# Starting credits on the semaphores whose first wait was for zero, with matching offsets in the wait arithmetic and the final wait

A Trainium2 kernel in raw Bass, reviewed for correctness before it was run.

## The reference

~~~python
import numpy as np
import jax
import jax.numpy as jnp
def _softmax(x, axis=-1):
    return jax.nn.softmax(x, axis=axis)
def _gelu(x):
    return jax.nn.gelu(x, approximate=True)
def _silu(x):
    return jax.nn.silu(x)
def _sigmoid(x):
    return jax.nn.sigmoid(x)
def _layernorm(x, axis=-1, eps=1e-05):
    m = jnp.mean(x, axis=axis, keepdims=True)
    v = jnp.var(x, axis=axis, keepdims=True)
    return (x - m) / jnp.sqrt(v + eps)
def _scatter_add(tgt, idx, src, axis=0):
    return tgt.at[idx].add(src)
def _segment_sum(src, seg, n):
    return jax.ops.segment_sum(src, seg, n)
kernel_name = 'mk_seq_postln_d1_jaxref_r8_73ab13'
def setup_inputs(seed: int=0):
    np.random.seed(seed)
    _w = jnp.asarray
    def _L0_attn_setup():
        import jax, jax.numpy as jnp
        import numpy as np
        HIDDEN = 256
        KEY = 256
        EPS = 1e-05
        key = jax.random.key(seed)
        k1, k2, k3 = jax.random.split(key, 3)
        B, S = (4, 256)
        x = jax.random.normal(k1, (B, S, HIDDEN), dtype=jnp.float32)
        bq = 1.0 / np.sqrt(HIDDEN)
        qkv = jax.random.uniform(k2, (HIDDEN, KEY * 3), minval=-bq, maxval=bq, dtype=jnp.float32)
        bo = 1.0 / np.sqrt(KEY)
        o_proj = jax.random.uniform(k3, (KEY, HIDDEN), minval=-bo, maxval=bo, dtype=jnp.float32)
        gamma = jnp.ones((HIDDEN,), dtype=jnp.float32)
        beta = jnp.zeros((HIDDEN,), dtype=jnp.float32)
        return {'x': x, 'qkv': qkv, 'o_proj': o_proj, 'gamma': gamma, 'beta': beta}
    _L0_attn_in = _L0_attn_setup()
    def _L0_ffn_setup():
        import jax, jax.numpy as jnp
        import numpy as np
        import math
        B, S, D = (2, 256, 256)
        H, HD = (16, 128)
        E, I = (4, 256)
        TOP_K = 2
        ROPE_THETA = 10000.0
        def _layernorm(x, w, b):
            mu = jnp.mean(x, axis=-1, keepdims=True)
            var = jnp.mean(jnp.square(x - mu), axis=-1, keepdims=True)
            return (x - mu) * jax.lax.rsqrt(var + 1e-05) * w + b
        def _rotate_half(x):
            x1, x2 = jnp.split(x, 2, axis=-1)
            return jnp.concatenate((-x2, x1), axis=-1)
        def _attention(h, wq, bq, wk, bk, wv, bv, wo, bo):
            b, s, _ = h.shape
            q = (h @ wq + bq).reshape(b, s, H, HD).transpose(0, 2, 1, 3)
            k = (h @ wk + bk).reshape(b, s, H, HD).transpose(0, 2, 1, 3)
            v = (h @ wv + bv).reshape(b, s, H, HD).transpose(0, 2, 1, 3)
            inv_freq = 1.0 / ROPE_THETA ** (jnp.arange(0, HD, 2, dtype=jnp.float32) / HD)
            freqs = jnp.arange(s, dtype=jnp.float32)[:, None] * inv_freq[None, :]
            emb = jnp.concatenate((freqs, freqs), axis=-1)
            cos = jnp.cos(emb)[None, None]
            sin = jnp.sin(emb)[None, None]
            q = q * cos + _rotate_half(q) * sin
            k = k * cos + _rotate_half(k) * sin
            scores = jnp.einsum('bhqd,bhkd->bhqk', q, k) / math.sqrt(HD)
            causal = jnp.tril(jnp.ones((s, s), bool))
            scores = jnp.where(causal[None, None], scores, jnp.finfo(jnp.float32).min)
            probs = jax.nn.softmax(scores.astype(jnp.float32), axis=-1).astype(q.dtype)
            out = jnp.einsum('bhqk,bhkd->bhqd', probs, v)
            out = out.transpose(0, 2, 1, 3).reshape(b, s, H * HD)
            return out @ wo + bo
        def _moe(h, w_gate, we1, be1, we2, be2):
            b, s, d = h.shape
            x = h.reshape(-1, d)
            t = x.shape[0]
            raw = jax.nn.softmax(x @ w_gate, axis=-1)
            top_vals, top_idx = jax.lax.top_k(raw, TOP_K)
            w = jax.nn.softmax(top_vals, axis=-1)
            comb = jnp.zeros((t, E), x.dtype).at[jnp.arange(t)[:, None], top_idx].add(w)
            hmid = jax.nn.gelu(jnp.einsum('td,edi->tei', x, we1) + be1[None], approximate=False)
            eout = jnp.einsum('tei,eid->ted', hmid, we2) + be2[None]
            out = jnp.einsum('te,ted->td', comb, eout)
            return out.reshape(b, s, d)
        key = jax.random.key(seed)
        ks = jax.random.split(key, 20)
        s = 0.02
        p = {'hidden_states': jax.random.normal(ks[0], (B, S, D), jnp.float32), 'wq': jax.random.normal(ks[1], (D, H * HD), jnp.float32) * s, 'bq': jnp.zeros((H * HD,), jnp.float32), 'wk': jax.random.normal(ks[2], (D, H * HD), jnp.float32) * s, 'bk': jnp.zeros((H * HD,), jnp.float32), 'wv': jax.random.normal(ks[3], (D, H * HD), jnp.float32) * s, 'bv': jnp.zeros((H * HD,), jnp.float32), 'wo': jax.random.normal(ks[4], (H * HD, D), jnp.float32) * s, 'bo': jnp.zeros((D,), jnp.float32), 'ln1_w': jnp.ones((D,), jnp.float32), 'ln1_b': jnp.zeros((D,), jnp.float32), 'ln2_w': jnp.ones((D,), jnp.float32), 'ln2_b': jnp.zeros((D,), jnp.float32), 'w_gate': jax.random.normal(ks[5], (D, E), jnp.float32) * s, 'we1': jax.random.normal(ks[6], (E, D, I), jnp.float32) * s, 'be1': jnp.zeros((E, I), jnp.float32), 'we2': jax.random.normal(ks[7], (E, I, D), jnp.float32) * s, 'be2': jnp.zeros((E, D), jnp.float32)}
        return p
    _L0_ffn_in = _L0_ffn_setup()
    _d = {'L0_attn_x': _L0_attn_in['x'], 'L0_attn_qkv': _L0_attn_in['qkv'], 'L0_attn_o_proj': _L0_attn_in['o_proj'], 'L0_attn_gamma': _L0_attn_in['gamma'], 'L0_attn_beta': _L0_attn_in['beta'], 'L0_ffn_wq': _L0_ffn_in['wq'], 'L0_ffn_bq': _L0_ffn_in['bq'], 'L0_ffn_wk': _L0_ffn_in['wk'], 'L0_ffn_bk': _L0_ffn_in['bk'], 'L0_ffn_wv': _L0_ffn_in['wv'], 'L0_ffn_bv': _L0_ffn_in['bv'], 'L0_ffn_wo': _L0_ffn_in['wo'], 'L0_ffn_bo': _L0_ffn_in['bo'], 'L0_ffn_ln1_w': _L0_ffn_in['ln1_w'], 'L0_ffn_ln1_b': _L0_ffn_in['ln1_b'], 'L0_ffn_ln2_w': _L0_ffn_in['ln2_w'], 'L0_ffn_ln2_b': _L0_ffn_in['ln2_b'], 'L0_ffn_w_gate': _L0_ffn_in['w_gate'], 'L0_ffn_we1': _L0_ffn_in['we1'], 'L0_ffn_be1': _L0_ffn_in['be1'], 'L0_ffn_we2': _L0_ffn_in['we2'], 'L0_ffn_be2': _L0_ffn_in['be2']}
    _x0 = _d['L0_attn_x']
    _d['L0_attn_x'] = jax.random.normal(jax.random.fold_in(jax.random.key(seed), 1), (2, 1024, 256), dtype=_x0.dtype)
    del _x0
    return _d
def reference(L0_attn_x, L0_attn_qkv, L0_attn_o_proj, L0_attn_gamma, L0_attn_beta, L0_ffn_wq, L0_ffn_bq, L0_ffn_wk, L0_ffn_bk, L0_ffn_wv, L0_ffn_bv, L0_ffn_wo, L0_ffn_bo, L0_ffn_ln1_w, L0_ffn_ln1_b, L0_ffn_ln2_w, L0_ffn_ln2_b, L0_ffn_w_gate, L0_ffn_we1, L0_ffn_be1, L0_ffn_we2, L0_ffn_be2):
    def _L0_attn_ref(x, qkv, o_proj, gamma, beta):
        import jax, jax.numpy as jnp
        import numpy as np
        HIDDEN = 256
        KEY = 256
        EPS = 1e-05
        residual = x
        mu = jnp.mean(x, axis=-1, keepdims=True)
        var = jnp.mean((x - mu) ** 2, axis=-1, keepdims=True)
        x_norm = (x - mu) / jnp.sqrt(var + EPS) * gamma + beta
        q = x_norm @ qkv[:, :KEY]
        k = x_norm @ qkv[:, KEY:2 * KEY]
        v = x_norm @ qkv[:, 2 * KEY:]
        scale = 1.0 / jnp.sqrt(jnp.float32(KEY))
        scores = jnp.einsum('bsk,btk->bst', q, k) * scale
        S_len = x.shape[1]
        causal = jnp.tril(jnp.ones((S_len, S_len), dtype=bool))
        scores = jnp.where(causal[None], scores, -jnp.inf)
        attn = jax.nn.softmax(scores, axis=-1)
        out = attn @ v
        out = out @ o_proj
        return out + residual
    def _L0_ffn_ref(hidden_states, wq, bq, wk, bk, wv, bv, wo, bo, ln1_w, ln1_b, ln2_w, ln2_b, w_gate, we1, be1, we2, be2):
        import jax, jax.numpy as jnp
        import numpy as np
        import math
        B, S, D = (2, 256, 256)
        H, HD = (16, 128)
        E, I = (4, 256)
        TOP_K = 2
        ROPE_THETA = 10000.0
        def _layernorm(x, w, b):
            mu = jnp.mean(x, axis=-1, keepdims=True)
            var = jnp.mean(jnp.square(x - mu), axis=-1, keepdims=True)
            return (x - mu) * jax.lax.rsqrt(var + 1e-05) * w + b
        def _rotate_half(x):
            x1, x2 = jnp.split(x, 2, axis=-1)
            return jnp.concatenate((-x2, x1), axis=-1)
        def _attention(h, wq, bq, wk, bk, wv, bv, wo, bo):
            b, s, _ = h.shape
            q = (h @ wq + bq).reshape(b, s, H, HD).transpose(0, 2, 1, 3)
            k = (h @ wk + bk).reshape(b, s, H, HD).transpose(0, 2, 1, 3)
            v = (h @ wv + bv).reshape(b, s, H, HD).transpose(0, 2, 1, 3)
            inv_freq = 1.0 / ROPE_THETA ** (jnp.arange(0, HD, 2, dtype=jnp.float32) / HD)
            freqs = jnp.arange(s, dtype=jnp.float32)[:, None] * inv_freq[None, :]
            emb = jnp.concatenate((freqs, freqs), axis=-1)
            cos = jnp.cos(emb)[None, None]
            sin = jnp.sin(emb)[None, None]
            q = q * cos + _rotate_half(q) * sin
            k = k * cos + _rotate_half(k) * sin
            scores = jnp.einsum('bhqd,bhkd->bhqk', q, k) / math.sqrt(HD)
            causal = jnp.tril(jnp.ones((s, s), bool))
            scores = jnp.where(causal[None, None], scores, jnp.finfo(jnp.float32).min)
            probs = jax.nn.softmax(scores.astype(jnp.float32), axis=-1).astype(q.dtype)
            out = jnp.einsum('bhqk,bhkd->bhqd', probs, v)
            out = out.transpose(0, 2, 1, 3).reshape(b, s, H * HD)
            return out @ wo + bo
        def _moe(h, w_gate, we1, be1, we2, be2):
            b, s, d = h.shape
            x = h.reshape(-1, d)
            t = x.shape[0]
            raw = jax.nn.softmax(x @ w_gate, axis=-1)
            top_vals, top_idx = jax.lax.top_k(raw, TOP_K)
            w = jax.nn.softmax(top_vals, axis=-1)
            comb = jnp.zeros((t, E), x.dtype).at[jnp.arange(t)[:, None], top_idx].add(w)
            hmid = jax.nn.gelu(jnp.einsum('td,edi->tei', x, we1) + be1[None], approximate=False)
            eout = jnp.einsum('tei,eid->ted', hmid, we2) + be2[None]
            out = jnp.einsum('te,ted->td', comb, eout)
            return out.reshape(b, s, d)
        a = _attention(_layernorm(hidden_states, ln1_w, ln1_b), wq, bq, wk, bk, wv, bv, wo, bo)
        h = hidden_states + a
        m = _moe(_layernorm(h, ln2_w, ln2_b), w_gate, we1, be1, we2, be2)
        return h + m
    x = L0_attn_x
    x = _layernorm(x + _L0_attn_ref(x, L0_attn_qkv, L0_attn_o_proj, L0_attn_gamma, L0_attn_beta), axis=-1)
    x = _layernorm(x + _L0_ffn_ref(x, L0_ffn_wq, L0_ffn_bq, L0_ffn_wk, L0_ffn_bk, L0_ffn_wv, L0_ffn_bv, L0_ffn_wo, L0_ffn_bo, L0_ffn_ln1_w, L0_ffn_ln1_b, L0_ffn_ln2_w, L0_ffn_ln2_b, L0_ffn_w_gate, L0_ffn_we1, L0_ffn_be1, L0_ffn_we2, L0_ffn_be2), axis=-1)
    return x
_drawn_inputs = setup_inputs
def setup_inputs(seed=0):
    import zlib
    import numpy as np
    out = dict(_drawn_inputs(seed))
    spreads = {'L0_attn_gamma': (1.0, 0.6),
     'L0_attn_beta': (0.0, 0.542),
     'L0_ffn_bq': (0.0, 0.8),
     'L0_ffn_bk': (0.0, 0.8),
     'L0_ffn_bv': (0.0, 0.1),
     'L0_ffn_bo': (0.0, 0.1),
     'L0_ffn_ln1_w': (1.0, 0.6),
     'L0_ffn_ln1_b': (0.0, 0.531),
     'L0_ffn_ln2_w': (1.0, 0.6),
     'L0_ffn_ln2_b': (0.0, 0.8),
     'L0_ffn_be1': (0.0, 0.8),
     'L0_ffn_be2': (0.0, 0.284)}
    factors = {'L0_ffn_wq': 8.0, 'L0_ffn_wk': 8.0, 'L0_ffn_wv': 2.768, 'L0_ffn_we1': 2.771}
    for name, (base, spread) in spreads.items():
        noise = np.random.default_rng([zlib.crc32(name.encode()), seed]).standard_normal(out[name].shape)
        drawn = base * np.exp(spread * noise) if base else spread * noise
        out[name] = jnp.asarray(drawn.astype(out[name].dtype))
    for name, factor in factors.items():
        out[name] = (out[name] * factor).astype(out[name].dtype)
    return out
~~~

## The kernel before

This version passed the check below.

Parts that the change does not touch are left out, as marked.

~~~python
from contextlib import ExitStack
import numpy as np
import concourse.bass as bass
from concourse import mybir
F32 = mybir.dt.float32
F32R = mybir.dt.float32r
BF16 = mybir.dt.bfloat16
ALU = mybir.AluOpType
ACT = mybir.ActivationFunctionType
AX = mybir.AxisListType
P = 128
BATCH, T, D = 2, 1024, 256
NT = T // P
KD = D // P
HEADS, HD = 16, 128
PAIRS = HEADS // 2
EXPERTS, INNER = 4, 256
EPS = 1e-5
CH = 512
NC = T // CH
TC = CH // P
MASKED = -1e30
S1_SCALE = 1.0 / 16.0
HEAD_SCALE = float(1.0 / np.sqrt(HD))
THETA = 10000.0
SECTIONS = ("S1", "PRO", "BODY", "LAST", "POST")
TG0 = [0, 1, 2, 3, 4, 6, 8, 10]
TG = [[i + 1] if i < 4 else [4, i - 3] for i in range(NT)]
NTG = 12
KEYS = [[(0, 256)], [(0, 256)], [(0, 384)], [(0, 512)],
        [(0, 512), (512, 256)], [(0, 512), (512, 256)], [(0, 512), (512, 384)], [(0, 512), (512, 512)]]
QK = [("qk", h, n) for h in range(2) for n in range(4)]
def _att(h, v):
    pv = lambda c: [("pv", x, c) for x in ((0, 1) if h is None else (h,))]
    wo = lambda c: [("wo", h, c, g) for g in range(2)]
    return pv(0) + wo(0) + [("v", x) for x in v[:1]] + pv(1) + [("v", x) for x in v[1:]] + wo(1)
SHARED = {
    "S1": QK + [("v", g) for g in range(4)] + _att(None, []),
    "PRO": QK[:4] + [("v", g) for g in range(4)],
    "BODY": QK[4:] + _att(0, [0, 1]) + QK[:4] + _att(1, [2, 3]),
    "LAST": QK[4:] + _att(0, []) + _att(1, []),
    "POST": [("mid", n) for n in range(2 * 2 * EXPERTS)],
}
class Count:
    def __init__(self, sem, s1=0, pro=0, body=0, last=0, post=0, step=1):
        self.sem, self.body, self.step = sem, body, step
        n = dict(zip(SECTIONS, (s1, pro, body * (PAIRS - 1), last, post)))
        self.first = {s: sum(n[x] for x in SECTIONS[:k]) for k, s in enumerate(SECTIONS)}
        self.batch = sum(n.values())
class Where:
    def __init__(self, eng, b, section, it=0):
        self.eng, self.b, self.section, self.it, self.known = eng, b, section, it, {}
    def wait(self, count, n):
        key = (count.batch * count.step, count.body * count.step)
        if key not in self.known:
            turns = self.it * key[1] if self.section == "BODY" else 0
            self.known[key] = self.eng.snap(self.b * key[0] + turns)
        self.eng.wait_ge(count.sem, self.known[key] + (count.first[self.section] + n + 1) * count.step)
    def place(self, use):
        return SHARED[self.section].index(use)
def build(nc, A):
    with ExitStack() as ctx:
        def sb(name, shape, dt=F32):
            return ctx.enter_context(nc.sbuf_tensor(name, shape, dt))
        def counted(name, **n):
            return Count(ctx.enter_context(nc.semaphore(name)), **n)
        def sem(name):
            return ctx.enter_context(nc.semaphore(name))
        ps_s = ctx.enter_context(nc.psum_tensor("ps_s", [P, 4, 512], F32))
        ps_t = ctx.enter_context(nc.psum_tensor("ps_t", [P, 2, 512], F32))
        ps_m = ctx.enter_context(nc.psum_tensor("ps_m", [P, 2, 512], F32))
        ident = sb("ident", [P, P])
        ident_bf = sb("ident_bf", [P, P], BF16)
        mask = sb("mask", [P, P])
        mask_bf = sb("mask_bf", [P, P], BF16)
        minus_half = sb("minus_half", [P, NT])
# ... lines 77 to 137 left out
        e21 = sb("e21", [P, NT, 1])
        comb = sb("comb", [P, NT, EXPERTS])
        const_ld = sem("const_ld")
        const_done = sem("const_done")
        x_ld = counted("x_ld", s1=2, step=16)
        norm_step = counted("norm_step", s1=3, pro=6, post=6)
        norm_rstd = counted("norm_rstd", s1=1, pro=2, post=2)
        norm_rows = counted("norm_rows", s1=8, pro=16, post=16)
        norm_T = counted("norm_T", s1=4, pro=4, post=4)
        norm_f = counted("norm_f", s1=4, pro=4, post=4)
        norm_hi = counted("norm_hi", s1=4, pro=4, post=4)
        norm_lo = counted("norm_lo", s1=4, pro=4, post=4)
        added = counted("added", pro=2, post=1)
        qk_ld = [counted("qkA_ld", s1=2, pro=4, body=4, step=16),
                 counted("qkB_ld", s1=2, pro=4, body=4, step=16)]
        v_ld = counted("v_ld", s1=1, pro=2, body=2, step=16)
        wo_ld = [counted("woA_ld", s1=1, pro=1, body=1, step=16),
                 counted("woB_ld", s1=1, body=1, last=1, step=16)]
        qk_w = [counted("qkA_w", s1=2, pro=2, body=2), counted("qkB_w", s1=2, pro=2, body=2)]
        v_w = counted("v_w", s1=2, pro=2, body=2)
        wo_w = [counted("woA_w", s1=2, pro=2, body=2), counted("woB_w", s1=2, body=2, last=2)]
        qk_mm = counted("qk_mm", s1=8, pro=4, body=8, last=4)
        s1_hi = counted("s1_hi", s1=8)
        s1_lo = counted("s1_lo", s1=8)
        qb_done = counted("qb_done", pro=4, body=8, last=4)
        swapped = [counted("swap_even", pro=4, body=8, last=4, step=16),
                   counted("swap_odd", pro=4, body=8, last=4, step=16)]
        rot_done = counted("rot_done", pro=4, body=8, last=4)
        cos_done = counted("cos_done", pro=4, body=8, last=4)
        rope_done = counted("rope_done", pro=4, body=8, last=4)
        qk_hi_done = counted("qk_hi_done", pro=4, body=8, last=4)
        qk_lo_done = counted("qk_lo_done", pro=4, body=8, last=4)
        v_mm = counted("v_mm", s1=4, pro=4, body=4)
        v_staged = counted("v_staged", s1=4, pro=4, body=4)
        v_split = [counted("vA_split", s1=8, pro=8, body=8), counted("vB_split", s1=8, body=8, last=8)]
        s_mm = counted("s_mm", s1=8, body=16, last=16)
        max_done = counted("max_done", s1=8, body=16, last=16)
        exp_done = counted("exp_done", s1=8, body=16, last=16)
        t_mm = counted("t_mm", s1=12, body=24, last=24)
        t_hi = counted("t_hi", s1=12, body=24, last=24)
        t_lo = counted("t_lo", s1=12, body=24, last=24)
        pv_mm = counted("pv_mm", s1=4, body=4, last=4)
        o_hi = counted("o_hi", s1=4, body=4, last=4)
        o_lo = counted("o_lo", s1=4, body=4, last=4)
        rinv_done = counted("rinv_done", s1=2, body=4, last=4)
        wo_mm = counted("wo_mm", s1=4, body=8, last=8)
        acc_done = counted("acc_done", s1=4, body=8, last=8)
        we_ld = counted("we_ld", last=1, post=1, step=16)
        we_hi = counted("we_hi", last=1, post=1)
        we_lo = counted("we_lo", last=1, post=1)
        be2_ld = counted("be2_ld", post=1, step=16)
        gate_mm = counted("gate_mm", post=1)
        gate_in = counted("gate_in", post=2)
        gate_exp = counted("gate_exp", post=2)
        GATE_LINKS = 23
        gate_link = counted("gate_link", post=GATE_LINKS)
        mid_mm = counted("mid_mm", post=16)
        gelu_done = counted("gelu_done", post=16)
        mid_hi = counted("mid_hi", post=16)
        mid_lo = counted("mid_lo", post=16)
        out_mm = counted("out_mm", post=16)
        mixed = counted("mixed", post=16)
        bias2 = counted("bias2", post=8)
        stored = counted("stored", post=1, step=16)
        block = ctx.enter_context(nc.Block())
        SETUP_DMAS = 11
        @block.sync
        def _(sp):
            w_attn = A["L0_attn_qkv"]
            def first_loads():
                for dst, src in ((cos_t[:, :], A["rope_cos"]), (sin_t[:, :], A["rope_sin"])):
                    sp.dma_start(dst, src).then_inc(const_ld, 16)
                with nc.allow_non_contiguous_dma(reason="a few short vectors, once"):
                    for m, name in enumerate(("attn_gamma", "ffn_ln1_w", "ffn_ln2_w")):
                        sp.dma_start(ln_w[:, m, :], A["L0_" + name].rearrange("(k p) -> p k", p=P)).then_inc(const_ld, 16)
                    for m, name in enumerate(("attn_beta", "ffn_ln1_b", "ffn_ln2_b")):
                        sp.dma_start(ln_b[:, m, :], A["L0_" + name].rearrange("(k p) -> p k", p=P)).then_inc(const_ld, 16)
                    sp.dma_start(be1[:, :, :].rearrange("p e i -> p (e i)"),
                                 A["L0_ffn_be1"].rearrange("e (i p) -> p (e i)", p=P)).then_inc(const_ld, 16)
                    sp.dma_start(w_gate[:, :, :], A["L0_ffn_w_gate"].rearrange("(k p) e -> p k e", p=P)).then_inc(const_ld, 16)
                    sp.dma_start(bo[:, 0, :], A["L0_ffn_bo"].partition_broadcast(P)).then_inc(const_ld, 16)
            def at(offset):
                return offset if isinstance(offset, int) else sp.snap(offset)
            def load_qk(w, h, head):
                cols = bass.ds(at(head * HD), HD)
                w.wait(qk_w[h], -1)
                sp.dma_start(wqk_st[:, h, 0], A["L0_ffn_wq"][:, cols].rearrange("(k p) n -> p k n", p=P)).then_inc(qk_ld[h].sem, 16)
                sp.dma_start(wqk_st[:, h, 1], A["L0_ffn_wk"][:, cols].rearrange("(k p) n -> p k n", p=P)).then_inc(qk_ld[h].sem, 16)
                sp.dma_start(bqk_st[:, h, 0:1], A["L0_ffn_bq"][cols].unsqueeze(1)).then_inc(qk_ld[h].sem, 16)
                sp.dma_start(bqk_st[:, h, 1:2], A["L0_ffn_bk"][cols].unsqueeze(1)).then_inc(qk_ld[h].sem, 16)
            def load_v(w, pair):
                cols = bass.ds(at(pair * 2 * HD), 2 * HD)
                w.wait(v_staged, -1)
                sp.dma_start(wv_st[:, :, :], A["L0_ffn_wv"][:, cols].rearrange("(k p) n -> p k n", p=P)).then_inc(v_ld.sem, 16)
                sp.dma_start(bv[:, 0, :], A["L0_ffn_bv"][cols].partition_broadcast(P)).then_inc(v_ld.sem, 16)
            def load_wo(w, h, head):
                rows_ = bass.ds(at(head * HD), HD)
                w.wait(wo_w[h], -1)
                sp.dma_start(wo_st[:, h, :], A["L0_ffn_wo"][rows_, :]).then_inc(wo_ld[h].sem, 16)
            def swap(w, g):
                w.wait(qb_done, g)
                r = g % 2
                half = HD // 2
                sp.dma_start(qs[0:half, r, :], qb[half:HD, r, :]).then_inc(swapped[r].sem, 16)
                sp.dma_start(qs[half:HD, r, :], qb[0:half, r, :]).then_inc(swapped[r].sem, 16)
            first_loads()
            with sp.Fori(0, BATCH) as b:
                w = Where(sp, b, "S1")
                b = sp.snap(b)
                x_rows = A["L0_attn_x"][bass.ds(b, 1)].rearrange("o (t p) d -> p (o t) d", p=P)
                w.wait(we_lo, -1)
                sp.dma_start(stage[:, :, :], x_rows).then_inc(x_ld.sem, 16)
                for h in range(2):
                    w.wait(qk_w[h], -1)
                    for j in range(2):
                        cols = slice(j * D + h * HD, j * D + (h + 1) * HD)
                        sp.dma_start(wqk_st[:, h, j], w_attn[:, cols].rearrange("(k p) n -> p k n", p=P)).then_inc(qk_ld[h].sem, 16)
                w.wait(v_w, -1)
                sp.dma_start(wv_st[:, :, :], w_attn[:, 2 * D:3 * D].rearrange("(k p) n -> p k n", p=P)).then_inc(v_ld.sem, 16)
                for h in range(2):
                    w.wait(wo_w[h], -1)
                    sp.dma_start(wo_st[:, h, :], A["L0_attn_o_proj"][h * P:(h + 1) * P, :]).then_inc(wo_ld[h].sem, 16)
                w.wait(v_split[1], 7)
                sp.dma_start(stage[:, :, :], x_rows).then_inc(x_ld.sem, 16)
                w = Where(sp, b, "PRO")
                load_qk(w, 0, 0)
                load_v(w, 0)
# ... lines 265 to 268 left out
                with sp.Fori(0, PAIRS - 1) as it:
                    w = Where(sp, b, "BODY", it)
                    swap(w, 0)
                    swap(w, 1)
# ... lines 273 to 282 left out
                    swap(w, 7)
                w = Where(sp, b, "LAST")
                swap(w, 0)
                swap(w, 1)
                load_wo(w, 1, HEADS - 1)
                swap(w, 2)
                swap(w, 3)
                w.wait(v_split[1], 7)
                sp.dma_start(stage[:, :, :].rearrange("p (e k) n -> p e k n", k=KD),
                             A["L0_ffn_we1"].rearrange("e (k p) n -> p e k n", p=P)).then_inc(we_ld.sem, 16)
                w = Where(sp, b, "POST")
                w.wait(we_lo, -1)
                sp.dma_start(stage[:, :, :].rearrange("p (e k) n -> p e k n", k=KD),
                             A["L0_ffn_we2"].rearrange("e (k p) n -> p e k n", p=P)).then_inc(we_ld.sem, 16)
                w.wait(rope_done, -1)
                sp.dma_start(be2[:, :, :], A["L0_ffn_be2"].partition_broadcast(P)).then_inc(be2_ld.sem, 16)
                out_rows = A["out"][bass.ds(b, 1)].rearrange("o (t p) d -> p (o t) d", p=P)
                w.wait(norm_rows, 15)
                sp.dma_start(out_rows, rows[:, :, :]).then_inc(stored.sem, 16)
            sp.wait_ge(stored.sem, 16 * BATCH)
        @block.gpsimd
        def _(pool):
            pool.memset(ident[:, :], 0.0)
            pool.memset(mask[:, :], 0.0)
            pool.memset(minus_half[:, :], -0.5)
            pool.memset(ones[:, :, :], 1.0)
            pool.memset(bias_scale[:, 0:1], HEAD_SCALE)
            pool.memset(bias_scale[:, 1:2], 1.0)
            pool.memset(beats[:, :, :, :], 0.0)
            pool.memset(pT_hi[:, NT - 1, 2 * P:3 * P].bitcast(F32), 0.0)
            pool.memset(pT_lo[:, NT - 1, 2 * P:3 * P].bitcast(F32), 0.0).then_inc(const_done, 1)
            pool.wait_ge(const_done, 1)
            pool.affine_select(out=ident[:, :], in_=ident[:, :], compare_op=ALU.not_equal, fill=1.0,
                               base=0, pattern=[[-1, P]], channel_multiplier=1)
            pool.affine_select(out=mask[:, :], in_=mask[:, :], compare_op=ALU.is_ge, fill=MASKED,
                               base=0, pattern=[[-1, P]], channel_multiplier=1).then_inc(const_done, 1)
            pool.wait_ge(const_done, 2)
            pool.tensor_copy(ident_bf[:, :], ident[:, :])
            pool.tensor_copy(mask_bf[:, :], mask[:, :]).then_inc(const_done, 1)
            def norm_power(w, n):
                w.wait(norm_step, 3 * n + 2)
                pool.tensor_tensor(rstd[:, :], var[:, :], minus_half[:, :], ALU.pow).then_inc(norm_rstd.sem, 1)
            def split(w, hi, lo, src, count, n):
                one = ones[:, :, :] if len(src.shape) == 3 else ones[:, :, 0]
                pool.tensor_tensor(hi, src, one.to_broadcast(src.shape), ALU.mult).then_inc(count.sem, 1)
                w.wait(count, n)
                pool.tensor_tensor(lo, src, hi.bitcast(F32), ALU.subtract).then_inc(count.sem, 1)
            def split_qk(w, h, k, last_dma, use):
                w.wait(qk_ld[h], last_dma)
                w.wait(qk_mm, use)
                if w.section != "S1":
                    pool.tensor_tensor(bqk[:, h, :], bqk_st[:, h, :], bias_scale[:, :], ALU.mult)
                flat = "p j k n -> p (j k n)"
                split(w, wqk_hi[:, h].rearrange(flat), wqk_lo[:, h].rearrange(flat),
                      wqk_st[:, h].rearrange(flat), qk_w[h], 2 * k)
            def split_v_weights(w, last_dma, use):
                w.wait(v_ld, last_dma)
                w.wait(v_mm, use)
                flat = "p k n -> p (k n)"
                split(w, wv_hi[:, :, :].rearrange(flat), wv_lo[:, :, :].rearrange(flat),
                      wv_st[:, :, :].rearrange(flat), v_w, 0)
            def split_wo(w, h, use):
                w.wait(wo_ld[h], 0)
                w.wait(wo_mm, use)
                split(w, wo_hi[:, h], wo_lo[:, h], wo_st[:, h], wo_w[h], 0)
            def split_values(w, h, g, k):
                w.wait(v_staged, g)
                tiles, cols = slice(2 * k, 2 * k + 2), slice(h * HD, (h + 1) * HD)
                split(w, v_hi[:, tiles, cols], v_lo[:, tiles, cols], stage[:, tiles, cols], v_split[h], 2 * k)
            def rotate(w, g, c):
                w.wait(swapped[g % 2], g // 2 * 2 + 1)
                if w.section != "PRO" or g >= 2:
                    w.wait(rope_done, g - 2)
                pool.tensor_tensor(rot[:, g % 2, :], qs[:, g % 2, :], sin_t[:, c * CH:(c + 1) * CH],
                                   ALU.mult).then_inc(rot_done.sem, 1)
            def low_qk(w, g, h):
                w.wait(qk_hi_done, g)
                hi, lo = ((q_hi, q_lo), (k_hi, k_lo))[g % 4 // 2]
                cols = slice(g % 2 * CH, (g % 2 + 1) * CH)
                pool.tensor_tensor(lo[:, h, cols], roped[:, g % 2, :], hi[:, h, cols].bitcast(F32),
                                   ALU.subtract).then_inc(qk_lo_done.sem, 1)
            def rope(w, g, h):
                for k in range(5):
                    if k < 4:
                        rotate(w, g + k, k % 2)
                    if k:
                        low_qk(w, g + k - 1, h)
            def low_expert(w, n):
                w.wait(we_hi, 0)
                lo = (q_lo, k_lo)[n]
                hi = (q_hi, k_hi)[n]
                pool.tensor_tensor(lo[:, :, :].rearrange("p h n -> p (h n)"), stage[:, :, :].rearrange("p t n -> p (t n)"),
                                   hi[:, :, :].rearrange("p h n -> p (h n)").bitcast(F32),
                                   ALU.subtract).then_inc(we_lo.sem, 1)
            with pool.Fori(0, BATCH) as b:
                w = Where(pool, b, "S1")
                norm_power(w, 0)
                split_qk(w, 0, 0, 1, -1)
                split_qk(w, 1, 0, 1, -1)
                split_v_weights(w, 0, -1)
                split_wo(w, 0, -1)
                split_wo(w, 1, -1)
                for k in range(4):
                    for h in range(2):
                        split_values(w, h, k, k)
                w = Where(pool, b, "PRO")
                split_qk(w, 0, 0, 3, -1)
                split_v_weights(w, 1, -1)
                norm_power(w, 0)
                norm_power(w, 1)
                split_wo(w, 0, -1)
                rope(w, 0, 0)
                for k in range(4):
# ... lines 396 to 399 left out
                with pool.Fori(0, PAIRS - 1) as it:
                    w = Where(pool, b, "BODY", it)
                    rope(w, 0, 1)
                    w.wait(pv_mm, -1)
# ... lines 404 to 415 left out
                    split_values(w, 0, 3, 3)
                w = Where(pool, b, "LAST")
                rope(w, 0, 1)
                w.wait(pv_mm, -1)
# ... lines 420 to 422 left out
                low_expert(w, 0)
                w = Where(pool, b, "POST")
                norm_power(w, 0)
                low_expert(w, 1)
# ... lines 427 to 432 left out
        def _(act):
# ... lines 434 to 440 left out
            def high_qk_s1(w, n):
                w.wait(qk_mm, n)
                hi = (q_hi, k_hi)[n % 4 // 2]
                act.activation(hi[:, n // 4, n % 2 * CH:(n % 2 + 1) * CH], ps_m[:, n % 2, :], ACT.Identity,
                               scale=S1_SCALE if n % 4 < 2 else 1.0).then_inc(s1_hi.sem, 1)
            def add_bias(w, g, h):
                w.wait(qk_mm, g)
                if w.section != "PRO" or g >= 2:
                    w.wait(rope_done, g - 2)
                j = g % 4 // 2
# ... lines 451 to 457 left out
            def exponent(w, n, i, a):
                w.wait(max_done, n)
                if i >= 2:
                    w.wait(t_mm, (n - i) // 8 * NTG + TG0[i - 1] - 1)
                elif w.section != "S1":
                    w.wait(t_mm, (n - i) // 8 * NTG - (1 if i else 3))
                k = (i + 1) * P
                act.activation(prob[:, i % 2, 0:k], ps_s[:, :, :].rearrange("p a n -> p (a n)")[:, i % 2 * T:i % 2 * T + k],
                               ACT.Exp, bias=nmax[:, a, i:i + 1], accum_out=rsum[:, a, i:i + 1]).then_inc(exp_done.sem, 1)
            def high_p(w, t0, i):
                for j, size in enumerate(TG[i]):
                    n = t0 + TG0[i] + j
                    w.wait(t_mm, n)
                    first = 4 * j + (4 if i < 4 else 0)
                    act.activation(pT_hi[:, first:first + size, i % 4 * P:(i % 4 + 1) * P],
                                   ps_t[:, n % 2, 0:size * P].rearrange("p (j q) -> p j q", q=P),
                                   ACT.Copy).then_inc(t_hi.sem, 1)
# ... lines 475 to 493 left out
            def high_expert(w, n):
# ... lines 495 to 498 left out
                act.activation(hi[:, :, :].rearrange("p h n -> p (h n)"), stage[:, :, :].rearrange("p t n -> p (t n)"),
                               ACT.Copy).then_inc(we_hi.sem, 1)
            with act.Fori(0, BATCH) as b:
                w = Where(act, b, "S1")
                norm_affine(w, 0)
                for n in range(8):
                    high_qk_s1(w, n)
                exponent(w, 0, 0, 0)
                attention(w, 0, 0, 0, 0, [(0, 0), (1, 1)], None, False)
                w = Where(act, b, "PRO")
                norm_affine(w, 1)
                add_bias(w, 0, 0)
# ... lines 511 to 515 left out
                with act.Fori(0, PAIRS - 1) as it:
                    w = Where(act, b, "BODY", it)
                    attention(w, 0, 0, 0, 0, [(0, 0)], (0, 1), True)
                    attention(w, 1, 8, NTG, 2, [(1, 1)], (4, 0), True)
                w = Where(act, b, "LAST")
                attention(w, 0, 0, 0, 0, [(0, 0)], (0, 1), True)
                attention(w, 1, 8, NTG, 2, [(1, 1)], None, False)
                high_expert(w, 0)
                w = Where(act, b, "POST")
                norm_affine(w, 2)
                w.wait(gate_in, 0)
# ... lines 527 to 537 left out
        def _(dve):
# ... lines 539 to 572 left out
            def stage_values(w, g):
                w.wait(v_mm, g)
                src = ps_m[:, w.place(("v", g)) % 2, :].rearrange("p (t n) -> p t n", n=D)
                dst = stage[:, 2 * g:2 * g + 2, :]
                if w.section == "S1":
                    dve.tensor_copy(dst, src).then_inc(v_staged.sem, 1)
                else:
                    dve.tensor_tensor(dst, src, bv[:, :, :].to_broadcast([P, 2, D]), ALU.add).then_inc(v_staged.sem, 1)
            def rotate(w, g, c):
                w.wait(qb_done, g)
                if w.section != "PRO" or g >= 2:
                    w.wait(qk_lo_done, g - 2)
                dve.tensor_tensor(roped[:, g % 2, :], qb[:, g % 2, :], cos_t[:, c * CH:(c + 1) * CH],
# ... lines 586 to 607 left out
            def accumulate(w, a, c, wo0, r0, use, base):
# ... lines 609 to 611 left out
                for g in range(2):
                    n = wo0 + 2 * c + g
                    w.wait(wo_mm, n)
                    if w.section != "S1":
                        w.wait(acc_done, n - 4)
# ... lines 617 to 687 left out
            def mix(w, u):
# ... lines 689 to 704 left out
                last.then_inc(bias2.sem, 1)
            with dve.Fori(0, BATCH) as b:
                w = Where(dve, b, "S1")
                w.wait(x_ld, 0)
                w.wait(stored, -1)
                norm(w, 0, stage, rows)
                split_norm(w)
# ... lines 712 to 717 left out
                attention(w, 0, 0, 0, 0, 0, 0, (0, 1), None, None, (), stage, False)
                w = Where(dve, b, "PRO")
                w.wait(acc_done, -1)
                dve.tensor_tensor(acc[:, :, :], acc[:, :, :], stage[:, :, :], ALU.add).then_inc(added.sem, 1)
# ... lines 722 to 733 left out
                with dve.Fori(0, PAIRS - 1) as it:
                    w = Where(dve, b, "BODY", it)
                    attention(w, 0, 0, 0, 0, 0, 0, (0,), 0, 0, (0, 1), acc, True)
                    attention(w, 1, 8, NTG, 2, 4, 2, (1,), 1, 4, (2, 3), acc, True)
                w = Where(dve, b, "LAST")
                attention(w, 0, 0, 0, 0, 0, 0, (0,), 0, 0, (), acc, True)
                attention(w, 1, 8, NTG, 2, 4, 2, (1,), 1, None, (), acc, False)
                w = Where(dve, b, "POST")
                w.wait(acc_done, -1)
                norm(w, 0, acc, rows)
# ... lines 744 to 759 left out
        def _(pe):
            pe.wait_ge(const_done, 3)
            pe.wait_ge(const_ld, 16 * SETUP_DMAS)
            def product(out, lhs, rhs, first, last):
                for k, (x, y) in enumerate(((0, 0), (0, 1), (1, 0))):
                    ins = pe.matmul(out, lhs[x], rhs[y], start=first and k == 0, stop=last and k == 2)
                return ins
            def norm_transpose(w, first_row):
                for u in range(4):
                    c, k = u // 2, u % 2
                    w.wait(norm_rows, first_row + TC * (c + 1) - 1)
                    for t in range(TC):
                        last = pe.transpose(ps_s[:, u, t * P:(t + 1) * P], rows[:, TC * c + t, k * P:(k + 1) * P], ident[:, :])
                    last.then_inc(norm_T.sem, 1)
            def shared_bank(w, use):
                n = w.place(use)
                if n >= 2:
                    w.wait(*free_of(w, n - 2))
                elif w.section in ("BODY", "LAST"):
                    w.wait(acc_done, n - 2)
                return ps_m[:, n % 2, :]
            def free_of(w, n):
                use = SHARED[w.section][n]
                kind = use[0]
                before = sum(u[0] == kind for u in SHARED[w.section][:n])
                if kind == "qk":
                    return (s1_lo if w.section == "S1" else qb_done), before
                return {"v": v_staged, "pv": o_lo, "wo": acc_done, "mid": gelu_done}[kind], before
            def project_qk(w, n, h, g):
                out = shared_bank(w, ("qk", h, g))
                j, c = g // 2, g % 2
                for k in range(KD):
                    last = product(out, (wqk_hi[:, h, j, k, :], wqk_lo[:, h, j, k, :]),
                                   (hT_hi[:, k, c * CH:(c + 1) * CH], hT_lo[:, k, c * CH:(c + 1) * CH]),
                                   k == 0, k == KD - 1)
                last.then_inc(qk_mm.sem, 1)
            def project_v(w, g):
                out = shared_bank(w, ("v", g))
                for t in range(2):
                    rows_ = slice((2 * g + t) * P, (2 * g + t + 1) * P)
                    for k in range(KD):
                        last = product(out[:, t * D:(t + 1) * D], (hT_hi[:, k, rows_], hT_lo[:, k, rows_]),
                                       (wv_hi[:, k, :], wv_lo[:, k, :]), k == 0, k == KD - 1)
                last.then_inc(v_mm.sem, 1)
            def scores(w, n, i, halves):
                if w.section != "S1" or i >= 2:
                    w.wait(exp_done, n - 2)
                tile = slice(i * P, (i + 1) * P)
                for piece, (k0, width) in enumerate(KEYS[i]):
# ... lines 809 to 814 left out
                    if diagonal:
                        last = pe.matmul(bank[:, i * P - k0:(i + 1) * P - k0], ident_bf[:, :], mask_bf[:, :],
                                         start=False, stop=True)
                last.then_inc(s_mm.sem, 1)
            def transposes(w, n, t0, i):
                w.wait(exp_done, n)
                for j, size in enumerate(TG[i]):
                    m = t0 + TG0[i] + j
                    if w.section != "S1" or m >= 2:
                        w.wait(t_lo, m - 2)
                    for k in range(size):
                        block_ = 4 * j + k
                        last = pe.transpose(ps_t[:, m % 2, k * P:(k + 1) * P],
                                            prob[:, i % 2, block_ * P:(block_ + 1) * P], ident[:, :])
                    last.then_inc(t_mm.sem, 1)
# ... lines 830 to 840 left out
            def out_project(w, c, halves, use, pv):
                for g in range(2):
# ... lines 843 to 845 left out
                    for t in range(2):
                        tile = slice((2 * g + t) * P, (2 * g + t + 1) * P)
                        for m, h in enumerate(halves):
                            last = product(out[:, t * D:(t + 1) * D], (oT_hi[:, h, tile], oT_lo[:, h, tile]),
                                           (wo_hi[:, h, :], wo_lo[:, h, :]), m == 0, m == len(halves) - 1)
                    last.then_inc(wo_mm.sem, 1)
            def attention(w, halves, use, n0, t0, pv0, fill, ends, ahead, v_ready, wo_ready):
                np_ = len(halves)
# ... lines 854 to 859 left out
                        fill(i)
                    if i == TC:
                        v_ready(0)
                        for h in halves:
                            outputs(w, 0, h, t0)
                    if i == TC + 1:
                        wo_ready()
                        out_project(w, 0, halves, use, pv0 + np_ - 1)
                    transposes(w, n0 + i, t0, i)
                if ends:
                    w.wait(v_w, 1)
                    project_v(w, ends[0])
                v_ready(1)
                for h in halves:
                    outputs(w, 1, h, t0)
                if ends:
                    project_v(w, ends[1])
                out_project(w, 1, halves, use, pv0 + 2 * np_ - 1)
            with pe.Fori(0, BATCH) as b:
                w = Where(pe, b, "S1")
                norm_transpose(w, 0)
                w.wait(norm_lo, 3)
                for n in range(8):
                    if n % 4 == 0:
                        w.wait(qk_w[n // 4], 1)
                    project_qk(w, n, n // 4, n % 4)
                w.wait(v_w, 1)
                for g in range(4):
                    project_v(w, g)
                w.wait(s1_lo, 7)
                scores(w, 0, 0, (0, 1))
                def s1_values(c):
                    for h in range(2):
                        w.wait(v_split[h], 4 * c + 3)
                def s1_weights():
                    for h in range(2):
                        w.wait(wo_w[h], 1)
                attention(w, (0, 1), None, 0, 0, 0, None, (), None, s1_values, s1_weights)
                w = Where(pe, b, "PRO")
                norm_transpose(w, 8)
                w.wait(norm_lo, 3)
                w.wait(qk_w[0], 1)
                for g in range(4):
                    project_qk(w, g, 0, g)
                w.wait(v_w, 1)
                for g in range(4):
                    project_v(w, g)
                w.wait(qk_lo_done, 3)
                scores(w, 0, 0, (0,))
                def pair(w, more):
                    def fill_b(i):
                        if i == 0:
                            w.wait(qk_w[1], -1)
                        project_qk(w, i, 1, i)
                    def fill_a(i):
                        if i == 0:
                            w.wait(qk_w[0], 1)
                        project_qk(w, 4 + i, 0, i)
                    def scores_b():
# ... lines 919 to 925 left out
                    attention(w, (0,), 0, 0, 0, 0, fill_b, (0, 1) if more else (), scores_b,
                              values_a, lambda: w.wait(wo_w[0], -1))
                    attention(w, (1,), 1, 8, NTG, 2, fill_a if more else None, (2, 3) if more else (),
                              scores_next if more else None,
                              lambda c: w.wait(v_split[1], 4 * c + 3), lambda: w.wait(wo_w[1], 1))
                with pe.Fori(0, PAIRS - 1) as it:
                    pair(Where(pe, b, "BODY", it), True)
                pair(Where(pe, b, "LAST"), False)
                w = Where(pe, b, "POST")
                norm_transpose(w, 0)
                w.wait(norm_lo, 3)
                for t in range(NT):
                    for k in range(KD):
                        last = pe.matmul(ps_t[:, 0, t * EXPERTS:(t + 1) * EXPERTS],
                                         hf[:, k, t // TC, t % TC * P:(t % TC + 1) * P], w_gate[:, k, :],
                                         start=(k == 0), stop=(k == KD - 1))
# ... lines 942 to 953 left out
                def expert_out(u):
                    e = u % EXPERTS
                    w.wait(mid_lo, 2 * u + 1)
                    for g in range(2):
# ... lines 958 to 967 left out
                        last.then_inc(out_mm.sem, 1)
                w.wait(we_lo, -1)
                expert_in(0)
                for u in range(8):
                    if u < 7:
                        expert_in(u + 1)
                    if u == 0:
                        w.wait(we_lo, 0)
                    expert_out(u)
_INS = ["L0_attn_x", "L0_attn_qkv", "L0_attn_o_proj", "L0_attn_gamma", "L0_attn_beta", "L0_ffn_wq", "L0_ffn_bq",
# ... lines 978 to 984 left out
def kernel(**inputs):
# ... lines 986 to 990 left out
    for name, a in [(n, inputs[n]) for n in _INS] + [("rope_cos", cos), ("rope_sin", sin)]:
        a = np.ascontiguousarray(a)
        arrays[f"in_{name}"] = a
        dram[name] = nc.dram_tensor(f"in_{name}", a.shape, mybir.dt.from_np(a.dtype), kind="ExternalInput").ap()
    dram["out"] = nc.dram_tensor("out_rows", (BATCH, T, D), F32, kind="ExternalOutput").ap()
# ... lines 996 to 999 left out
~~~

## The change

Eight groups of semaphores are waited on in the first batch before anything has incremented them, so those waits asked for the value zero. The change gives each of them a `lead` of one unit, which the engine that owns the semaphore posts with `sem_inc` before its batch loop. `Where.wait` adds the same lead to every target, so each of these waits now asks for a positive count that a real increment reaches. The final wait on `stored` is moved up by the same amount.

~~~diff
--- before.py
+++ after.py
@@ -41,10 +41,10 @@
     "LAST": QK[4:] + _att(0, []) + _att(1, []),
     "POST": [("mid", n) for n in range(2 * 2 * EXPERTS)],
 }
 class Count:
-    def __init__(self, sem, s1=0, pro=0, body=0, last=0, post=0, step=1):
-        self.sem, self.body, self.step = sem, body, step
+    def __init__(self, sem, s1=0, pro=0, body=0, last=0, post=0, step=1, lead=0):
+        self.sem, self.body, self.step, self.lead = sem, body, step, lead
         n = dict(zip(SECTIONS, (s1, pro, body * (PAIRS - 1), last, post)))
         self.first = {s: sum(n[x] for x in SECTIONS[:k]) for k, s in enumerate(SECTIONS)}
         self.batch = sum(n.values())
 class Where:
@@ -54,9 +54,12 @@
         key = (count.batch * count.step, count.body * count.step)
         if key not in self.known:
             turns = self.it * key[1] if self.section == "BODY" else 0
             self.known[key] = self.eng.snap(self.b * key[0] + turns)
-        self.eng.wait_ge(count.sem, self.known[key] + (count.first[self.section] + n + 1) * count.step)
+        self.eng.wait_ge(count.sem, self.known[key] + (count.lead + count.first[self.section] + n + 1) * count.step)
+    def lead(self, *counts):
+        for count in counts:
+            self.eng.sem_inc(count.sem, count.lead * count.step)
     def place(self, use):
         return SHARED[self.section].index(use)
 def build(nc, A):
     with ExitStack() as ctx:
@@ -152,12 +155,12 @@
                  counted("qkB_ld", s1=2, pro=4, body=4, step=16)]
         v_ld = counted("v_ld", s1=1, pro=2, body=2, step=16)
         wo_ld = [counted("woA_ld", s1=1, pro=1, body=1, step=16),
                  counted("woB_ld", s1=1, body=1, last=1, step=16)]
-        qk_w = [counted("qkA_w", s1=2, pro=2, body=2), counted("qkB_w", s1=2, pro=2, body=2)]
-        v_w = counted("v_w", s1=2, pro=2, body=2)
-        wo_w = [counted("woA_w", s1=2, pro=2, body=2), counted("woB_w", s1=2, body=2, last=2)]
-        qk_mm = counted("qk_mm", s1=8, pro=4, body=8, last=4)
+        qk_w = [counted("qkA_w", lead=1, s1=2, pro=2, body=2), counted("qkB_w", lead=1, s1=2, pro=2, body=2)]
+        v_w = counted("v_w", lead=1, s1=2, pro=2, body=2)
+        wo_w = [counted("woA_w", lead=1, s1=2, pro=2, body=2), counted("woB_w", lead=1, s1=2, body=2, last=2)]
+        qk_mm = counted("qk_mm", lead=1, s1=8, pro=4, body=8, last=4)
         s1_hi = counted("s1_hi", s1=8)
         s1_lo = counted("s1_lo", s1=8)
         qb_done = counted("qb_done", pro=4, body=8, last=4)
         swapped = [counted("swap_even", pro=4, body=8, last=4, step=16),
@@ -166,9 +169,9 @@
         cos_done = counted("cos_done", pro=4, body=8, last=4)
         rope_done = counted("rope_done", pro=4, body=8, last=4)
         qk_hi_done = counted("qk_hi_done", pro=4, body=8, last=4)
         qk_lo_done = counted("qk_lo_done", pro=4, body=8, last=4)
-        v_mm = counted("v_mm", s1=4, pro=4, body=4)
+        v_mm = counted("v_mm", lead=1, s1=4, pro=4, body=4)
         v_staged = counted("v_staged", s1=4, pro=4, body=4)
         v_split = [counted("vA_split", s1=8, pro=8, body=8), counted("vB_split", s1=8, body=8, last=8)]
         s_mm = counted("s_mm", s1=8, body=16, last=16)
         max_done = counted("max_done", s1=8, body=16, last=16)
@@ -179,13 +182,13 @@
         pv_mm = counted("pv_mm", s1=4, body=4, last=4)
         o_hi = counted("o_hi", s1=4, body=4, last=4)
         o_lo = counted("o_lo", s1=4, body=4, last=4)
         rinv_done = counted("rinv_done", s1=2, body=4, last=4)
-        wo_mm = counted("wo_mm", s1=4, body=8, last=8)
+        wo_mm = counted("wo_mm", lead=1, s1=4, body=8, last=8)
         acc_done = counted("acc_done", s1=4, body=8, last=8)
         we_ld = counted("we_ld", last=1, post=1, step=16)
         we_hi = counted("we_hi", last=1, post=1)
-        we_lo = counted("we_lo", last=1, post=1)
+        we_lo = counted("we_lo", lead=1, last=1, post=1)
         be2_ld = counted("be2_ld", post=1, step=16)
         gate_mm = counted("gate_mm", post=1)
         gate_in = counted("gate_in", post=2)
         gate_exp = counted("gate_exp", post=2)
@@ -197,9 +200,9 @@
         mid_lo = counted("mid_lo", post=16)
         out_mm = counted("out_mm", post=16)
         mixed = counted("mixed", post=16)
         bias2 = counted("bias2", post=8)
-        stored = counted("stored", post=1, step=16)
+        stored = counted("stored", lead=1, post=1, step=16)
         block = ctx.enter_context(nc.Block())
         SETUP_DMAS = 11
         @block.sync
         def _(sp):
@@ -240,8 +243,9 @@
                 half = HD // 2
                 sp.dma_start(qs[0:half, r, :], qb[half:HD, r, :]).then_inc(swapped[r].sem, 16)
                 sp.dma_start(qs[half:HD, r, :], qb[0:half, r, :]).then_inc(swapped[r].sem, 16)
             first_loads()
+            Where(sp, 0, "S1").lead(stored)
             with sp.Fori(0, BATCH) as b:
                 w = Where(sp, b, "S1")
                 b = sp.snap(b)
                 x_rows = A["L0_attn_x"][bass.ds(b, 1)].rearrange("o (t p) d -> p (o t) d", p=P)
@@ -298,9 +302,9 @@
                 sp.dma_start(be2[:, :, :], A["L0_ffn_be2"].partition_broadcast(P)).then_inc(be2_ld.sem, 16)
                 out_rows = A["out"][bass.ds(b, 1)].rearrange("o (t p) d -> p (o t) d", p=P)
                 w.wait(norm_rows, 15)
                 sp.dma_start(out_rows, rows[:, :, :]).then_inc(stored.sem, 16)
-            sp.wait_ge(stored.sem, 16 * BATCH)
+            sp.wait_ge(stored.sem, 16 * (stored.lead + BATCH))
         @block.gpsimd
         def _(pool):
             pool.memset(ident[:, :], 0.0)
             pool.memset(mask[:, :], 0.0)
@@ -373,8 +377,9 @@
                 hi = (q_hi, k_hi)[n]
                 pool.tensor_tensor(lo[:, :, :].rearrange("p h n -> p (h n)"), stage[:, :, :].rearrange("p t n -> p (t n)"),
                                    hi[:, :, :].rearrange("p h n -> p (h n)").bitcast(F32),
                                    ALU.subtract).then_inc(we_lo.sem, 1)
+            Where(pool, 0, "S1").lead(*qk_w, v_w, *wo_w, we_lo)
             with pool.Fori(0, BATCH) as b:
                 w = Where(pool, b, "S1")
                 norm_power(w, 0)
                 split_qk(w, 0, 0, 1, -1)
@@ -874,8 +879,9 @@
                     outputs(w, 1, h, t0)
                 if ends:
                     project_v(w, ends[1])
                 out_project(w, 1, halves, use, pv0 + 2 * np_ - 1)
+            Where(pe, 0, "S1").lead(v_mm, qk_mm, wo_mm)
             with pe.Fori(0, BATCH) as b:
                 w = Where(pe, b, "S1")
                 norm_transpose(w, 0)
                 w.wait(norm_lo, 3)
~~~

## The check

The check is the build for the chip, then a run in the instruction-level simulator with its race detector on. The run must end, and the outputs must be finite and agree with the reference within bounds. The ways it can end:

A. it passes
B. a data race: two accesses to the same memory (SBUF, PSUM or DRAM) that nothing orders, a PSUM bank conflict among them
C. a semaphore race: a wait that different increments can meet, or an increment or clear that is not ordered with a wait and can change what the wait sees
D. deadlock or hang: instructions wait on each other for ever, whether the build finds the cycle, the simulator stops, or the run times out
E. NaN or inf turns up in an output or on the way
F. wrong values: finite, but they differ from the reference by more than the check allows
G. a read of memory that was never written or still holds another tile's data, or an access out of bounds
H. the build refuses the kernel: no space, an operand or instruction that the hardware rules do not allow, or a check of the builder such as low-precision accumulation
I. the chip stops the program with an error

## The review, before the run

The change moves counts only. No operand, buffer, bank or arithmetic instruction differs. The risks are a wait left at the old base, a lead posted too late, a lead that an unordered increment could stand in for, and the legality of `sem_inc` itself.

**Coverage of the offset.** `Where.wait` now uses `(count.lead + count.first[self.section] + n + 1) * count.step`. The lead stays outside the cached `self.known[key]`, so semaphores that share a key but differ in lead stay correct. The only direct wait shown on a led semaphore is the last one on `stored`. It became `16 * (stored.lead + BATCH)` = 48, against 16 from the lead plus two stores of 16. `const_done` and `const_ld` have no lead, and their direct waits are unchanged.

**Counts with real numbers.**
- `qk_w[0]`, batch 0, S1: the loader waits for 1, which is the lead. After the high split the pool waits for 1+0+0+1 = 2. PE's `w.wait(qk_w[n // 4], 1)` wants 3, which is the lead plus two.
- `qk_mm`, batch 0: `split_qk(..., -1)` wants 1. ScalarE's `high_qk_s1(w, 0)` wants 2, met by the first projection. One batch is 8+4+56+4 = 72, so batch 1 starts at 73, the value that the last projection leaves.
- `we_lo`: two per batch. S1 wants 1, then 3. In POST of batch 0, `w.wait(we_lo, -1)` wants 2 and `(we_lo, 0)` wants 3.
- `stored`: DVE wants 16 in batch 0 and 32 in batch 1. The first comes from the lead, the second from batch 0's store.
- `v_w`, `wo_w`, `v_mm` and `wo_mm` follow the same pattern.

**Owners.** Each lead is posted by the engine that makes the later increments. The pool posts `*qk_w, v_w, *wo_w, we_lo`, whose later increments come from `split` and `low_expert`. PE posts `v_mm, qk_mm, wo_mm`, whose later increments come from matmuls. SP posts `stored`, whose later increments come from a DMA that SP issues. The lead comes first in that engine's program order, so no later increment can meet the first wait in its place.

**Deadlock at the start.**
- SP posts `stored` right after `first_loads()`, with no wait before it. It then blocks on `we_lo` >= 1.
- The pool posts `we_lo` after its own constants, with waits only on `const_done`, which it increments itself.
- PE posts after `const_done` 3 and `const_ld` 176. `first_loads` issues 2+3+3+1+1+1 = 11 DMAs, which is 176.
- DVE needs `x_ld` and `stored`. The pool runs `norm_power` before `split_qk` waits on PE's `qk_mm` lead, and PE's posting does not depend on the pool's loop. There is no cycle.

**Missing leads.** The S1 waits with `n = -1` shown are `we_lo`, `qk_w`, `v_w`, `wo_w`, `qk_mm`, `v_mm`, `wo_mm` and `stored`. These are exactly the led set. The `v_staged`, `rope_done`, `pv_mm` and `acc_done` waits with -1 are in later sections and have positive bases.

**Memory ordering.** Every later wait asks for the same real increment as before, because both sides rose by one unit. The first waits still guard nothing that has been used. The lead need not signal completion of earlier work, so its being a sequencer operation does no harm. PSUM bank turns through `shared_bank` and `free_of` are untouched.

**Least trust: `stored`.** It now receives a sequencer increment of 16 and DMA increments. The Trainium skill, "DMA: Bandwidth & Descriptors", advises dedicating a semaphore to DMA and having it at 0 at its first DMA use; this one stands at 16. The value is still a multiple of 16. The lead precedes the DMA's issue on SP, and DVE's wait for 16 precedes the store through `w.wait(norm_rows, 15)`. Batch 1's store already met a nonzero value in the earlier version, so only a rule against mixed sources, or one on the value at the first DMA use, would object. The other dependence is that `sem_inc(sem, value)` is accepted on SP, Pool and PE.

Shapes, dtypes, initialisation and numerics are unchanged.

Chances: A 77%, B 1%, C 8%, D 3%, E 1%, F 1%, G 1%, H 7%, I 1%.

Forecast: A

## The result

The version passed the check.

## Which parts matter

Each of these was run through the same check:

- the change without its part at lines 244 to 302 (from `with sp.Fori(0, BATCH) as b:`) of the kernel before: deadlocked ("DeadlockException: Deadlock detected! / simulate(): machine quiescent with 31 timeline(s) still parked — deadlock: /   core 0 I-1805: parked on SemWait { wait: SyncWait { sync_type: semaphore, id: 163, ant_name: Some("stored"), wait_mode: sem_ge_reg, wait_value: None, wait_reg: Some("DVE_tmp_1802") }, receive_overhead_ns: 7 }")

## Why

The change raises a wait target and posts the same amount, once, on the same semaphore. It holds only where both halves agree.

**`stored`, decided by a run.** `counted("stored", lead=1, post=1, step=16)` turns DVE's `w.wait(stored, -1)` in S1 of batch 0 into (1 + 0 - 1 + 1) * 16 = 16. `Where(sp, 0, "S1").lead(stored)` posts 16 before SP's batch loop, with no wait ahead of it.

The run without the part at lines 244 to 302 removes that line and the corrected final wait, but keeps `lead=1`. It deadlocked with `stored` named in a wait that uses a `DVE_tmp` register.

In code order, the waiter is DVE, just after `w.wait(x_ld, 0)` and before `norm(w, 0, stage, rows)`. The only other increment is SP's `sp.dma_start(out_rows, rows[:, :, :]).then_inc(stored.sem, 16)`, at the end of the same trip.

SP cannot get there. In S1 it must first pass `w.wait(v_split[1], 7)`. That needs the pool's `split_values`, which waits on `v_staged`, and DVE's `stage_values` increments `v_staged` only after the wait where DVE stands. The lead cuts this circle.

**Batch 1.** DVE then asks for 32: 16 from the lead and 16 from batch 0's store. The old rows must therefore have been stored before `norm` writes `rows` again.

**The final wait.** `sp.wait_ge(stored.sem, 16 * (stored.lead + BATCH))` asks for 48, the lead plus two stores. Left at 32, it could be met by the lead and the first store alone, so it would no longer cover the second store. Not run on its own.

**The other leads.** `Where(pool, 0, "S1").lead(*qk_w, v_w, *wo_w, we_lo)` and `Where(pe, 0, "S1").lead(v_mm, qk_mm, wo_mm)` work the same way.
- SP's first `w.wait(we_lo, -1)` asks for 1. The pool posts it after waits on `const_done`, which the pool itself increments.
- The pool's `w.wait(qk_mm, use)` asks for 1. PE posts it after `const_done` and the 11 setup loads, and neither depends on the pool's loop.
- `qk_mm` counts 8 + 4 + 56 + 4 = 72 per batch, so batch 1 begins by asking for 73, the value reached when batch 0's last projection has finished.

All three calls stand before their `Fori`. Inside the loop, a second lead in batch 1 would let the waits on that semaphore that come after it pass one increment early. Not run.

**The cache in `Where.wait`.** `self.known` is keyed by the two sizes only, and the lead is added outside it. This matters because `v_mm` and `v_staged` both have key (36, 4), and only `v_mm` has a lead.

In the pool's S1, `split_v_weights` waits on `v_mm` first. Had the lead been folded into the cached value, `w.wait(v_staged, g)` with g = 3 would ask for 5 while S1 supplies 4. The fifth needs PE's PRO `project_v`, which needs `v_w` from the pool's later PRO split, so that wait could never be met. Not run.

**The step.** `lead()` multiplies by `count.step`. An increment of 1 on `stored` would leave DVE short of 16. Not run.

**What is not settled.** The pool and PE leads were not removed in any run; their need rests on the arithmetic. The one run took out the posting on `stored` and the correction of the final wait together. The message gives a register and no value, so the trip is inferred from code order.

## On a chip

The Trainium skill, "DMA: Bandwidth & Descriptors", says to dedicate a semaphore to DMA and that it must be 0 at its first DMA use, while `stored` now stands at 16 from `sem_inc` when the first store uses it. The simulator accepted this; whether a chip does was not run.

## The review in hindsight

The forecast was right. Two steps decided it. The first was the list under "Missing leads", which matched each printed S1 wait with `n = -1` to a posted lead. The second was "Deadlock at the start", which showed that each `lead` call is reached without waiting on any engine's batch loop.

The run without the SP part shows that `stored` needs its posting: with the target raised and nothing posted, DVE parks there. The review's worry about that semaphore was another one, the mixing of a sequencer increment with DMA increments, and the simulator did not object to it.

The note that the lead "stays outside the cached `self.known[key]`" was also sound, though it named no pair of semaphores that shares a key. `v_mm` and `v_staged` on the pool are such a pair. No real flaw.

## What to carry to other kernels

When a wait's target is raised by a starting credit, find the instruction that posts the credit and check that it comes once, before the loop, at a point its engine can reach without the waiter. The run without the posting line shows what half of such a change does: the first waiter parks and the other engines stop behind it. Check also waits written by hand outside the helper, such as a final wait on a store, since the helper's offset does not reach them. Where a DMA increments the semaphore, weigh the credit against the rule given under On a chip.
